# A change to a kernel

A Trainium2 kernel in Tile for eight cores. Each change is traced through the code before it is run; then its result is given, and at the end why.

## The inputs

From the reference program:

~~~python
kernel_name = 'mk_sandwich_d1_jaxref_r8_f4ca7e'
~~~

The reference program's inputs, by name, type and shape, before any split over the cores:

~~~text
L0_attn_x: bfloat16 [8, 512, 128]
L0_attn_w_q: bfloat16 [16, 64, 128]
L0_attn_w_k: bfloat16 [16, 64, 128]
L0_attn_w_v: bfloat16 [16, 64, 128]
L0_attn_w_o: bfloat16 [1024, 128]
L0_ffn_wqkv: bfloat16 [2, 128, 1536]
L0_ffn_q_scale: bfloat16 [2, 64]
L0_ffn_k_scale: bfloat16 [2, 64]
L0_ffn_wo: bfloat16 [2, 512, 128]
L0_ffn_ln_g: bfloat16 [2, 128]
L0_ffn_ln_b: bfloat16 [2, 128]
L0_ffn_w1: bfloat16 [2, 128, 682]
L0_ffn_b1: bfloat16 [2, 682]
L0_ffn_w2: bfloat16 [2, 341, 128]
L0_ffn_b2: bfloat16 [2, 128]
~~~

## The kernel

This version passes the check below.

~~~python
import math
import numpy as np
import ml_dtypes
import concourse.bass as bass
from concourse import mybir
BF = mybir.dt.bfloat16
F32 = mybir.dt.float32
AF = mybir.ActivationFunctionType
OP = mybir.AluOpType
AX = mybir.AxisListType
T = 512
HID = 341
SET_E = "natural_log_exp_and_others"
SET_G = "gelu_and_others"
def input_shard_spec():
    return {"L0_attn_x": (("core_a", "core_b", "hbm"), None, None)}
def _const_mats():
    eye = np.eye(128, dtype=np.float64)
    cen = eye - 1.0 / 128
    cl = cen.copy()
    cl[64:] = 0
    cu = cen.copy()
    cu[:64] = 0
    ones = np.full((128, 128), 1.0 / 128)
    blk = np.zeros((128, 2))
    blk[:64, 0] = 1
    blk[64:, 1] = 1
    key = np.arange(128)[:, None]
    q = np.arange(64)[None, :]
    ok = (key - q >= 0) & (key - q <= 64)
    m = np.where(ok, 0.0, -1e30)
    m_first = np.where(ok & (key >= 64), 0.0, -1e30)
    std = np.concatenate([m, m], axis=1)
    first = np.concatenate([m_first, m], axis=1)
    e64 = np.tile(np.eye(64), (2, 8))
    mt = np.tile(m.T, (2, 1))
    mtf = np.tile(m_first.T, (2, 1))
    caus = np.where(np.arange(128)[None, :] >= np.arange(128)[:, None], 0.0, -1e30)
    ct = [np.tile(caus[:, 64 * h:64 * h + 64].T, (2, 1)) for h in range(2)]
    a = np.concatenate([eye, cen, ones, blk, caus, ct[0], ct[1], e64], axis=1)
    b = np.concatenate([cl, cu, std, first, mt, mtf], axis=1)
    return a.astype(ml_dtypes.bfloat16), b.astype(ml_dtypes.bfloat16)
def _rope_tables():
    dh = 64
    half = np.arange(0, dh, 2, dtype=np.float32)
    inv = (1.0 / 10000.0 ** (half / dh)).astype(np.float32)
    t = np.arange(T, dtype=np.float32)
    fr = t[:, None] * inv[None, :]
    fr = np.concatenate([fr, fr], axis=-1).astype(np.float64)
    base = ((half + 0.4 * dh) / (1.4 * dh)).astype(np.float64)
    power = (t.astype(np.float64) - T // 2) / 32.0
    sc = base[None, :] ** power[:, None]
    sc = np.concatenate([sc, sc], axis=-1)
    sgn = np.where(np.arange(dh) < 32, -1.0, 1.0)
    a = np.stack([np.cos(fr) * sc, np.cos(fr) / sc], axis=1)
    b = np.stack([np.sin(fr) * sc * sgn, np.sin(fr) / sc * sgn], axis=1)
    a = a.reshape(4, 128, 2, 64).transpose(1, 0, 2, 3).reshape(128, 512)
    b = b.reshape(4, 128, 2, 64).transpose(1, 0, 2, 3).reshape(128, 512)
    return np.concatenate([a, b], axis=1).astype(np.float32)
def kernel(tc, ins, outs):
    nc = tc.nc
    PS = bass.MemoryType.PSUM
    x = ins["L0_attn_x"]
    out = outs[0]
    ca, cb = _const_mats()
    ca_d = nc.inline_tensor(ca, name="const_a")
    cb_d = nc.inline_tensor(cb, name="const_b")
    rope_d = nc.inline_tensor(_rope_tables(), name="const_rope")
    nosync = mybir.DependencyInfo(mybir.DependencyClass.NoSync, mybir.DependencyReason.DATA)
    with (
        tc.tile_pool(name="cst", bufs=1) as cst,
        tc.tile_pool(name="wk", bufs=4) as wk,
        tc.tile_pool(name="pp", bufs=6) as pp,
        tc.tile_pool(name="psA", bufs=4, space=PS) as psA,
        tc.tile_pool(name="psB", bufs=4, space=PS) as psB,
    ):
        phase = {"load": None, "insts": []}
        def new_phase(table):
            ld = nc.scalar.preload_act_table_set(table)
            for i in phase["insts"]:
                tc.add_manual_dep(ld.ins, i.ins.name, nosync, reason="table order")
            phase["load"], phase["insts"] = ld, [ld]
        def act(o, i, f, **kw):
            r = nc.scalar.activation(o, i, f, **kw)
            if phase["load"] is not None:
                tc.add_manual_dep(r.ins, phase["load"].ins.name, nosync, reason="table order")
            phase["insts"].append(r)
            return r
        banks = {"use": "m", "k": 0}
        mix = ("A" * 4 + "B" * 4)
        def M(name="psm", shape=(128, 512), dt=F32):
            w = banks["use"]
            if w == "m":
                w = mix[banks["k"] % 8]
                banks["k"] += 3
            return (psA if w == "A" else psB).tile(list(shape), dt, name=name, tag=w)
        xT = cst.tile([128, T], BF, name="xT")
        wT = [cst.tile([128, 1024], BF, name=f"w{i}T") for i in range(3)]
        cat = cst.tile([128, ca_d.shape[1]], BF, name="cat")
        cbt = cst.tile([128, cb_d.shape[1]], BF, name="cbt")
        rope = cst.tile([128, 2, 4, 2, 64], F32, name="rope")
        nc.scalar.dma_start(out=cat[:], in_=ca_d[:, :])
        nc.sync.dma_start_transpose(out=xT[:].unsqueeze(1), in_=x[0])
        for wt, nm in zip(wT, ("L0_attn_w_q", "L0_attn_w_k", "L0_attn_w_v")):
            nc.sync.dma_start_transpose(out=wt[:].unsqueeze(1), in_=ins[nm][:, :, :].flatten_outer_dims())
        new_phase(SET_E)
        eye = cat[:, 0:128]
        cen = cat[:, 128:256]
        ones = cat[:, 256:384]
        blk = cat[:, 384:386]
        caus = cat[:, 386:514]
        caus_t = [cat[:, 514:642], cat[:, 642:770]]
        e64 = cat[:, 770:1282]
        cen_l = cbt[:, 0:128]
        cen_u = cbt[:, 128:256]
        m_std = cbt[:, 256:384]
        m_first = cbt[:, 384:512]
        mask_t = cbt[:, 512:640]
        mask_tf = cbt[:, 640:768]
        wqkv = cst.tile([128, 2, 1536], BF, name="wqkv")
        qk_s = cst.tile([128, 2, 2, 64], BF, name="qk_s")
        wo1 = cst.tile([128, 8, 128], BF, name="wo1")
        wo = cst.tile([128, 2, 4, 128], BF, name="wo")
        w1 = cst.tile([128, 2, 2 * HID], BF, name="w1")
        w2 = cst.tile([128, 2, 3, 128], BF, name="w2")
        b1r = cst.tile([1, 2, 2 * HID], BF, name="b1r")
        vecs = cst.tile([128, 3, 2], BF, name="vecs")
        w1g = cst.tile([128, 2, 6, 128], BF, name="w1g")
        b1f = cst.tile([128, 2, 6], F32, name="b1f")
        one1 = cst.tile([1, 1], BF, name="one1")
        V1 = cst.tile([128, 4, 16, 65], BF, name="V1")
        VO = cst.tile([128, 2, 4, 8, 65], BF, name="VO")
        VE = cst.tile([128, 2, 4, 8, 65], BF, name="VE")
        QK = cst.tile([128, 2, 8, 64 + T], BF, name="QK")
        OTL = cst.tile([128, 2, 4, T], BF, name="OTL")
        UT = cst.tile([128, 2, 3, T], BF, name="UT")
        XS = [cst.tile([128, T + 1], BF, name=f"XS{i}") for i in range(4)]
        mhalf = cst.tile([128, 2], F32, name="mhalf")
        nc.vector.memset(mhalf[:], -0.5)
        eps = cst.tile([128, 1], F32, name="eps")
        lnb = cst.tile([128, 1], F32, name="lnb")
        nc.vector.memset(eps[:], 1e-5)
        nc.vector.memset(lnb[:], 0.5 * 17 * math.log(2.0))
        nc.gpsimd.memset(V1[:, :, :, 64:65], 1.0)
        nc.gpsimd.memset(w2[64:128, :, 2], 0.0)
        for t_ in XS:
            nc.gpsimd.memset(t_[:], 0.0)
        nc.vector.memset(b1f[:], 0.0)
        nc.vector.memset(one1[:], 1.0)
        nc.vector.memset(w1g[:, :, 2:6:3, 85:128], 0.0)
        sp = nc.sync.dma_start
        sp(out=wo1[:], in_=ins["L0_attn_w_o"][:, :].rearrange("(k p) d -> p k d", p=128))
        sp(out=wqkv[:, 0], in_=ins["L0_ffn_wqkv"][0])
        sp(out=cbt[:], in_=cb_d[:, :])
        sp(out=rope[:].rearrange("p a b c d -> p (a b c d)"), in_=rope_d[:, :])
        for i, nm in enumerate(("L0_ffn_q_scale", "L0_ffn_k_scale")):
            sp(out=qk_s[:, :, i, :], in_=ins[nm][:, :].partition_broadcast(128))
        with nc.allow_non_contiguous_dma(reason="small vectors"):
            sp(out=wo[:], in_=ins["L0_ffn_wo"][:, :, :].rearrange("l (k p) d -> p l k d", p=128))
            for i, nm in enumerate(("L0_ffn_ln_g", "L0_ffn_ln_b", "L0_ffn_b2")):
                sp(out=vecs[:, i, :], in_=ins[nm][:, :].rearrange("l p -> p l"), allow_slow_non_contiguous=True)
            sp(out=w1[:], in_=ins["L0_ffn_w1"][:, :, :].rearrange("l c n -> c l n"))
            sp(out=b1r[:], in_=ins["L0_ffn_b1"][:, :].unsqueeze(0))
            for l in range(2):
                sp(out=w2[:, l, 0:2], in_=ins["L0_ffn_w2"][l][0:256].rearrange("(k p) d -> p k d", p=128))
            sp(out=w2[:85, :, 2], in_=ins["L0_ffn_w2"][:, 256:341].rearrange("l p d -> p l d"))
            sp(out=wqkv[:, 1], in_=ins["L0_ffn_wqkv"][1])
        def ln_rs(dps, n):
            sq = wk.tile([128, 256], BF, name="lnsq")
            nc.scalar.activation(sq[:, :n], dps, AF.Square)
            vps = M("varps")
            nc.tensor.matmul(vps[:, :n], lhsT=ones, rhs=sq[:, :n], start=True, stop=True)
            rs = wk.tile([128, 256], F32, name="lnrs")
            act(rs[:, :n], vps[:, :n], AF.Ln, bias=eps[:])
            act(rs[:, :n], rs[:, :n], AF.Exp, scale=-0.5)
            return rs
        xn = cst.tile([128, T], BF, name="xn")
        QT = cst.tile([128, 8, T], BF, name="QT")
        KT = cst.tile([128, 8, T], BF, name="KT")
        OT = cst.tile([128, 8, T], BF, name="OT")
        RL = cst.tile([128, 16 + 16, 4], F32, name="RL")
        x1 = cst.tile([128, T], BF, name="x1")
        x1n = cst.tile([128, 4, 128], BF, name="x1n")
        vecf = cst.tile([128, 3, 2], F32, name="vecf")
        wo1c = cst.tile([128, 8, 128], BF, name="wo1c")
        wsum = cst.tile([128, 8], F32, name="wsum")
        tabA = cst.tile([128, 2, 4, 2, 64], BF, name="tabA")
        tabB = cst.tile([128, 2, 4, 2, 64], BF, name="tabB")
        w2c = cst.tile([128, 3, 128], BF, name="w2c")
        w2s = cst.tile([128, 3], F32, name="w2s")
        mine = [cst.tile([128, 256 + h], BF, name=f"mine{h}") for h in range(2)]
        every = [cst.tile([128, 8, 256 + h], BF, name=f"every{h}") for h in range(2)]
        okc = cst.tile([128, 2], F32, name="okc")
        anyf = cst.tile([1, 1], F32, name="anyf")
        anyi = cst.tile([1, 1], mybir.dt.int32, name="anyi")
        st = {"proj": [0, 0], "att": [0] * 4, "step": [0] * 4, "prep": 0}
        def project(h):
            while h and st["proj"][0] < 2:
                yield
            c0 = 256 * h
            cs = slice(c0, c0 + 256)
            dps = M("xps")
            nc.tensor.matmul(dps[:, :256], lhsT=cen, rhs=xT[:, cs], start=True, stop=True)
            rs = ln_rs(dps[:, :256], 256)
            nc.vector.tensor_tensor(xn[:, cs], dps[:, :256], rs[:, :256], OP.mult)
            yield
            k = h
            for qd in range(4):
                for dst, w in ((QT, wT[0]), (KT, wT[1])):
                    ps = M("qkps")
                    p3 = ps[:].rearrange("p (a t) -> p a t", a=2)
                    for i in range(2):
                        p = 2 * qd + i
                        nc.tensor.matmul(p3[:, i, :], lhsT=w[:, p * 128:(p + 1) * 128], rhs=xn[:, cs], start=True, stop=True)
                    k += 1
                    if k % 2 == 0:
                        nc.scalar.activation(dst[:, 2 * qd:2 * qd + 2, cs], p3, AF.Copy)
                    else:
                        nc.vector.tensor_copy(dst[:, 2 * qd:2 * qd + 2, cs], p3)
                if qd % 2 == 0:
                    i = qd // 2
                    for c in (2 * h, 2 * h + 1):
                        ps = M("vps")
                        nc.tensor.matmul(ps[:], lhsT=xn[:, c * 128:(c + 1) * 128], rhs=wT[2][:, i * 512:(i + 1) * 512], start=True, stop=True)
                        src = ps[:].rearrange("p (b d) -> p b d", d=64)
                        if c % 2 == 0:
                            nc.scalar.activation(V1[:, c, 8 * i:8 * i + 8, 0:64], src, AF.Copy)
                        else:
                            nc.vector.tensor_copy(V1[:, c, 8 * i:8 * i + 8, 0:64], src)
                st["proj"][h] = qd + 1
                yield
        def norm_O(O, idx, on):
            o3 = O[:, 0:260].rearrange("p (b d) -> p b d", d=65)
            rl = RL[:, idx, :]
            nc.vector.reciprocal(rl.unsqueeze(2), o3[:, :, 64:65])
            nc.vector.tensor_tensor(
                on.rearrange("p (b d) -> p b d", d=64), o3[:, :, 0:64],
                rl.unsqueeze(2).to_broadcast([128, 4, 64]), OP.mult,
            )
        def transposed(on, n):
            tp = M("otps", (128, n, 128), BF)
            for i in range(n):
                nc.tensor.transpose(tp[:, i, :], on[:, i * 128:(i + 1) * 128], eye)
            return tp
        def row_max_attn(c, qd):
            nm = wk.tile([128, 4], BF, name="nm")
            n = (c + 1) * 128
            for hl in range(4):
                r0 = (hl % 2) * 64
                p = 2 * qd + hl // 2
                s = M("Sn")
                nc.tensor.matmul(s[:, 0:n], lhsT=QT[r0:r0 + 64, p, c * 128:n], rhs=KT[r0:r0 + 64, p, 0:n], start=True, stop=False, skip_group_check=True)
                nc.tensor.matmul(s[:, c * 128:n], lhsT=caus, rhs=eye, start=False, stop=True, skip_group_check=True)
                mx = wk.tile([128, 1], F32, name="mx")
                nc.vector.tensor_reduce(mx[:], s[:, 0:n], AX.X, OP.max)
                nc.vector.tensor_scalar(nm[:, hl:hl + 1], mx[:], -1.0, None, OP.mult)
            return nm
        def row_max_local(l, u, i):
            nm = wk.tile([128, 4], BF, name="nml")
            for h in range(4):
                r0 = (h % 2) * 64
                s = M("Sn")
                nc.tensor.matmul(s[:, 0:128], lhsT=(m_first if u == 0 else m_std), rhs=eye, start=True, stop=False, skip_group_check=True)
                for w in range(2):
                    q0 = u * 128 + w * 64
                    nc.tensor.matmul(
                        s[w * 64:w * 64 + 64, 0:128],
                        lhsT=QK[r0:r0 + 64, l, 4 * i + h // 2, 64 + q0:128 + q0],
                        rhs=QK[r0:r0 + 64, l, 4 * i + 2 + h // 2, q0:q0 + 128],
                        start=False, stop=True, skip_group_check=True,
                    )
                mx = wk.tile([128, 1], F32, name="mx")
                nc.vector.tensor_reduce(mx[:], s[:, 0:128], AX.X, OP.max)
                nc.vector.tensor_scalar(nm[:, h:h + 1], mx[:], -1.0, None, OP.mult)
            return nm
        safe = False
        quads = [(c, qd) for c in range(4) for qd in range(4)]
        def attn_lane():
            while quads:
                c, qd = quads.pop(0)
                while st["proj"][0] <= qd or (c >= 2 and st["proj"][1] <= qd):
                    yield
                cs = slice(c * 128, (c + 1) * 128)
                blocks = list(range(c, -1, -1))
                groups = [blocks[i:i + 2] for i in range(0, len(blocks), 2)]
                Ps = []
                if safe:
                    nm = row_max_attn(c, qd)
                for g in groups:
                    S = [M("Se"), M("So")]
                    n = len(g)
                    if g[0] == c:
                        for hf in range(2):
                            for par in range(2):
                                r = slice(64 * par, 64 * par + 64)
                                nc.tensor.matmul(
                                    S[par][:, 0:256].rearrange("p (j h q) -> p j h q", j=2, h=2)[:, :, hf],
                                    lhsT=caus_t[hf][r, :], rhs=e64[r, 0:128].rearrange("p (j q) -> p j q", j=2),
                                    start=(hf == 0), stop=False, skip_group_check=True,
                                )
                    for bi, kb in enumerate(g):
                        for j in range(2):
                            for par in range(2):
                                r0 = par * 64
                                nc.tensor.matmul(
                                    S[par][:, (bi * 2 + j) * 128:(bi * 2 + j + 1) * 128],
                                    lhsT=KT[r0:r0 + 64, 2 * qd + j, kb * 128:(kb + 1) * 128],
                                    rhs=QT[r0:r0 + 64, 2 * qd + j, cs],
                                    start=(g[0] != c and bi == 0 and j == 0), stop=True,
                                    skip_group_check=True,
                                )
                                if safe:
                                    nc.tensor.matmul(
                                        S[par][:, (bi * 2 + j) * 128:(bi * 2 + j + 1) * 128],
                                        lhsT=nm[:, 2 * j + par:2 * j + par + 1].to_broadcast([128, 128]), rhs=eye,
                                        start=False, stop=True, skip_group_check=True,
                                    )
                    P = pp.tile([128, 2, 2, 2, 128], BF, name="P")
                    for par in range(2):
                        act(P[:, par, 0:n].rearrange("p b j q -> p (b j q)"), S[par][:, 0:n * 256], AF.Exp, scale=0.125)
                    Ps.append((g, P))
                    yield
                O = M("O")
                order = [(kb, bi, P) for g, P in Ps for bi, kb in enumerate(g)]
                order = order[1:] + order[:1]
                for ki, (kb, bi, P) in enumerate(order):
                    for j in range(2):
                        for par in range(2):
                            hl = 2 * j + par
                            nc.tensor.matmul(
                                O[:, hl * 65:hl * 65 + 65],
                                lhsT=P[:, par, bi, j, :],
                                rhs=V1[:, kb, 4 * qd + hl, :],
                                start=(ki == 0 and hl == 0), stop=(ki == len(order) - 1),
                                skip_group_check=True,
                            )
                on = wk.tile([128, 256], BF, name="on")
                norm_O(O, 4 * c + qd, on[:])
                yield
                tp = transposed(on, 2)
                nc.vector.tensor_copy(OT[:, 2 * qd:2 * qd + 2, cs], tp[:])
                st["att"][c] += 1
                yield
        def prep_tab(l):
            nc.gpsimd.tensor_tensor(tabA[:, l], rope[:, 0], qk_s[:, l].unsqueeze(1).to_broadcast([128, 4, 2, 64]), OP.mult)
            for hf in range(2):
                o = 32 * hf
                s2 = qk_s[:, l, :, 32 - o:64 - o].unsqueeze(1).to_broadcast([128, 4, 2, 32])
                nc.gpsimd.tensor_tensor(tabB[:, l, :, :, o:o + 32], rope[:, 1, :, :, o:o + 32], s2, OP.mult)
        def prep_ffn(l):
            if l == 0:
                nc.vector.tensor_copy(vecf[:], vecs[:])
            for ag in range(2):
                dst = w1g[:, l, 3 * ag:3 * ag + 3].rearrange("p a b -> p (a b)")[:, 0:HID]
                nc.gpsimd.tensor_scalar(dst, w1[:, l, ag * HID:(ag + 1) * HID], vecf[:, 0, l:l + 1], None, OP.mult)
            bps = M("b1ps")
            for ag in range(2):
                for ci, r in enumerate((128, 128, 85)):
                    k = 3 * ag + ci
                    o = ag * HID + ci * 128
                    nc.tensor.matmul(bps[:r, k:k + 1], lhsT=w1[:, l, o:o + r], rhs=vecs[:, 1, l:l + 1], start=True, stop=False)
                    nc.tensor.matmul(bps[:r, k:k + 1], lhsT=b1r[0:1, l, o:o + r], rhs=one1[:], start=False, stop=True)
            for c, r in ((slice(0, 2), 128), (slice(2, 3), 85)):
                v = slice(None)
                nc.vector.tensor_copy(b1f[:r, l].rearrange("p (g c) -> p g c", c=3)[:, v, c], bps[:r, 0:6].rearrange("p (g c) -> p g c", c=3)[:, v, c])
            yield
        def prep():
            while st["proj"][1] < 2:
                yield
            nc.gpsimd.memset(VO[:, :, :, :, 64:65], 1.0)
            nc.gpsimd.memset(VE[0:64, :, 0], 0.0)
            nc.gpsimd.memset(QK[:, :, :, 0:64], 0.0)
            nc.vector.tensor_reduce(wsum[:], wo1[:], AX.X, OP.add)
            nc.vector.tensor_scalar(wsum[:], wsum[:], 1.0 / 128, None, OP.mult)
            yield
            nc.gpsimd.tensor_tensor(wo1c[:], wo1[:], wsum[:].unsqueeze(2).to_broadcast([128, 8, 128]), OP.subtract)
            prep_tab(0)
            st["prep0"] = 1
            while st["att"][2] < 2:
                yield
            yield from prep_ffn(0)
            st["prep"] = 1
            yield from prep_ffn(1)
            prep_tab(1)
            st["prep"] = 2
            nc.vector.tensor_reduce(w2s[:], w2[:, 1], AX.X, OP.add)
            nc.vector.tensor_scalar(w2s[:], w2s[:], 1.0 / 128, None, OP.mult)
            yield
            nc.gpsimd.tensor_tensor(w2c[:], w2[:, 1], w2s[:].unsqueeze(2).to_broadcast([128, 3, 128]), OP.subtract)
            st["w2c"] = 1
            yield
        def x1n_lane():
            for u in range(4):
                while st["step"][u] < 4:
                    yield
                x1p = M("x1p", (128, 128), BF)
                h, j = divmod(u, 2)
                while st["step"][2 * h + 1] < 4:
                    yield
                nc.tensor.transpose(x1p[:], x1[:, 256 * h + j:256 * h + 256:2], eye)
                nc.vector.tensor_copy(x1n[:, u], x1p[:])
                yield
        def skew(dst, u, f, n=128):
            for hp in range(2):
                r = slice(64 * hp, 64 * hp + 64)
                k = slice(u * 128 + hp, u * 128 + hp + n)
                f(dst[r, k], r, k)
        def resid1(u):
            cs = slice(u * 128, (u + 1) * 128)
            n = 128
            ap = M("aps")
            for p in range(8):
                nc.tensor.matmul(ap[:, :n], lhsT=wo1c[:, p, :], rhs=OT[:, p, cs], start=(p == 0), stop=(p == 7))
            rs = ln_rs(ap[:, :n], n)
            t1 = wk.tile([128, 128], BF, name="t1")
            nc.vector.tensor_tensor(t1[:], ap[:, :n], rs[:, :n], OP.mult)
            nc.vector.tensor_tensor(x1[:, cs], t1[:], xT[:, cs], OP.add)
            yield
            dps = M("dps")
            nc.tensor.matmul(dps[:, :n], lhsT=cen, rhs=x1[:, cs], start=True, stop=True)
            rs = ln_rs(dps[:, :n], n)
            skew(XS[0], u, lambda o, r, k: nc.vector.tensor_tensor(o, dps[r, :n], rs[r, :n], OP.mult))
            yield
        def local_attn(l, u, X, XA):
            c0 = u * 128
            cs = slice(c0, c0 + 128)
            SQ = wk.tile([128, 8, 128], BF, name="SQ")
            for i in range(2):
                sqp = M("sqp")
                for b in range(4):
                    col = (b // 2) * 512 + (2 * i + b % 2) * 128
                    nc.tensor.matmul(sqp[:, b * 128:(b + 1) * 128], lhsT=wqkv[:, l, col:col + 128], rhs=X[:, cs], start=True, stop=True)
                nc.scalar.activation(SQ[:, 4 * i:4 * i + 4].rearrange("p a t -> p (a t)"), sqp[:], AF.Square)
            yield
            ssp = M("ssp")
            for b in range(8):
                nc.tensor.matmul(ssp[:, 2 * b:2 * b + 2], lhsT=SQ[:, b, :], rhs=blk, start=True, stop=True)
            rn = wk.tile([128, 16], F32, name="rn")
            nc.vector.tensor_scalar(rn[:], ssp[:, 0:16], 1e-24, None, OP.max)
            while l == 1 and u < 2 and (0, 1) not in gated:
                yield True
            act(rn[:], rn[:], AF.Ln, scale=float(2 ** 17))
            act(rn[:], rn[:], AF.Exp, scale=-0.5, bias=lnb[:])
            yield
            ms = []
            for i in range(2):
                qp = M("qp")
                for a in range(2):
                    col = a * 512 + 256 * i
                    nc.tensor.matmul(qp[:, 256 * a:256 * a + 256], lhsT=X[:, cs], rhs=wqkv[:, l, col:col + 256], start=True, stop=True)
                qn = wk.tile([128, 8, 64], BF, name="qn")
                nc.vector.tensor_tensor(qn[:], qp[:].rearrange("p (a d) -> p a d", d=64), rn[:, 8 * i:8 * i + 8].unsqueeze(2).to_broadcast([128, 8, 64]), OP.mult)
                q4 = qn[:].rearrange("p (a h) d -> p a h d", a=2)
                m1 = wk.tile([128, 2, 4, 64], BF, name="m1")
                m2 = wk.tile([128, 2, 4, 64], BF, name="m2")
                nc.gpsimd.tensor_tensor(m1[:], q4, tabA[:, l, u].unsqueeze(2).to_broadcast([128, 2, 4, 64]), OP.mult)
                for hf in range(2):
                    o = 32 * hf
                    nc.vector.tensor_tensor(m2[:, :, :, o:o + 32], q4[:, :, :, 32 - o:64 - o], tabB[:, l, u, :, o:o + 32].unsqueeze(2).to_broadcast([128, 2, 4, 32]), OP.mult)
                ms.append((m1, m2))
                if i == 0:
                    vp = M("vp")
                    nc.tensor.matmul(vp[:], lhsT=X[:, cs], rhs=wqkv[:, l, 1024:1536], start=True, stop=True)
                    nc.scalar.activation(VO[:, l, u, :, 0:64], vp[:].rearrange("p (h d) -> p h d", d=64), AF.Copy)
                    nc.sync.dma_start(out=VE[64:128, l, u], in_=VO[0:64, l, u])
                    if u < 3:
                        nc.sync.dma_start(out=VE[0:64, l, u + 1], in_=VO[64:128, l, u])
                    yield
            yield
            on = wk.tile([128, 512], BF, name="onl")
            def scores(i):
                tp = M("tp")
                m1f = ms[i][0][:].rearrange("p a h d -> p (a h d)")
                m2f = ms[i][1][:].rearrange("p a h d -> p (a h d)")
                for b in range(4):
                    s = slice(b * 128, (b + 1) * 128)
                    nc.tensor.matmul(tp[:, s], lhsT=m1f[:, s], rhs=eye, start=True, stop=False)
                    nc.tensor.matmul(tp[:, s], lhsT=m2f[:, s], rhs=eye, start=False, stop=True)
                nc.scalar.activation(QK[:, l, 4 * i:4 * i + 4, 64 + c0:64 + c0 + 128], tp[:].rearrange("p (b t) -> p b t", b=4), AF.Copy)
            def softmax(i):
                P = pp.tile([128, 2, 2, 2, 64], BF, name="PL", bufs=4)
                if safe:
                    nm = row_max_local(l, u, i)
                S = [M("Se"), M("So")]
                if u:
                    for par in range(2):
                        r = slice(64 * par, 64 * par + 64)
                        nc.tensor.matmul(S[par][:, 0:256], lhsT=mask_t[r, :], rhs=e64[r, 0:256], start=True, stop=False, skip_group_check=True)
                else:
                    for w, mk in enumerate((mask_tf, mask_t)):
                        for par in range(2):
                            r = slice(64 * par, 64 * par + 64)
                            nc.tensor.matmul(
                                S[par][:, 0:256].rearrange("p (j w q) -> p j w q", j=2, w=2)[:, :, w],
                                lhsT=mk[r, :], rhs=e64[r, 0:128].rearrange("p (j q) -> p j q", j=2),
                                start=(w == 0), stop=False, skip_group_check=True,
                            )
                for j in range(2):
                    for w in range(2):
                        for par in range(2):
                            r0 = par * 64
                            q0 = c0 + w * 64
                            nc.tensor.matmul(
                                S[par][:, (j * 2 + w) * 64:(j * 2 + w + 1) * 64],
                                lhsT=QK[r0:r0 + 64, l, 4 * i + 2 + j, q0:q0 + 128],
                                rhs=QK[r0:r0 + 64, l, 4 * i + j, 64 + q0:128 + q0],
                                start=False, stop=True, skip_group_check=True,
                            )
                if safe:
                    for j in range(2):
                        for par in range(2):
                            nc.tensor.matmul(
                                S[par][:, j * 128:(j + 1) * 128],
                                lhsT=nm[:, 2 * j + par:2 * j + par + 1].to_broadcast([128, 128]), rhs=eye,
                                start=False, stop=True, skip_group_check=True,
                            )
                for par in range(2):
                    act(P[:, par].rearrange("p j w q -> p (j w q)"), S[par][:, 0:256], AF.Exp, scale=8.0)
                return P
            def values(i, P):
                O = M("OL")
                for w in (1, 0):
                    for j in range(2):
                        for par in range(2):
                            hl = 2 * j + par
                            nc.tensor.matmul(
                                O[w * 64:(w + 1) * 64, hl * 65:hl * 65 + 65],
                                lhsT=P[:, par, j, w, :],
                                rhs=(VO if w else VE)[:, l, u, 4 * i + hl, :],
                                start=(hl == 0), stop=True, skip_group_check=True,
                            )
                norm_O(O, 16 + 8 * l + 2 * u + i, on[:, i * 256:(i + 1) * 256])
            scores(0)
            yield
            P0 = softmax(0)
            scores(1)
            yield
            values(0, P0)
            P1 = softmax(1)
            yield
            values(1, P1)
            yield
            t4 = transposed(on, 4)
            nc.vector.tensor_copy(OTL[:, l, :, cs], t4[:])
            yield
            yp = M("yp")
            n = 128
            for p in range(4):
                nc.tensor.matmul(yp[:, :n], lhsT=wo[:, l, p, :], rhs=OTL[:, l, p, cs], start=(p == 0), stop=(p == 3))
            skew(XA, u, lambda o, r, k: nc.vector.tensor_tensor(o, yp[r, :n], X[r, k], OP.add))
            yield
        def ffn_norm(l, h, XA, hn):
            dps = M("fps")
            nc.tensor.matmul(dps[:, :256], lhsT=cen, rhs=XA[:, 256 * h:256 * h + 256], start=True, stop=True)
            rs = ln_rs(dps[:, :256], 256)
            nc.vector.tensor_tensor(hn[:], dps[:, :256], rs[:], OP.mult)
        def ffn_gate(l, h, hn):
            for ci in range(3):
                p = M("gp")
                for ag in (1, 0):
                    nc.tensor.matmul(p[:, 256 * ag:256 * ag + 256], lhsT=w1g[:, l, 3 * ag + ci], rhs=hn[:], start=True, stop=True)
                g = wk.tile([128, 256], BF, name="g")
                act(g[:], p[:, 256:512], AF.Gelu, bias=b1f[:, l, 3 + ci:4 + ci])
                nc.vector.scalar_tensor_tensor(UT[:, l, ci, 256 * h:256 * h + 256], p[:, 0:256], b1f[:, l, ci:ci + 1], g[:], OP.add, OP.mult)
        def ffn_out(h, XA, XN):
            n = 256
            yp = M("y2")
            for ci in range(3):
                nc.tensor.matmul(yp[:, :n], lhsT=w2[:, 0, ci, :], rhs=UT[:, 0, ci, 256 * h:256 * h + 256], start=(ci == 0), stop=(ci == 2))
            skew(XN, 2 * h, lambda o, r, k: nc.vector.scalar_tensor_tensor(o, yp[r, :n], vecf[r, 2, 0:1], XA[r, k], OP.add, OP.add), n)
        XB = cst.tile([128, T + 1], BF, name="XB")
        nc.gpsimd.memset(XB[:], 0.0)
        hns = {}
        fins = {}
        def gates(pairs):
            last = pairs[-1][0] == 1
            if last:
                banks["use"] = "m"
                for _, h in pairs:
                    final_base(h)
            new_phase(SET_G)
            for l, h in pairs:
                ffn_gate(l, h, hns[l, h])
            if not last:
                new_phase(SET_E)
        def final_base(h):
            b0 = 256 * h
            fins[h] = fp = M("fp")
            for j in range(2):
                o = fp[:, j * 128:(j + 1) * 128]
                nc.tensor.matmul(o, lhsT=XB[:, b0 + j:b0 + 256:2], rhs=cen_l, start=(j == 0), stop=False, skip_group_check=True)
                nc.tensor.matmul(o, lhsT=XB[:, b0 + 1 + j:b0 + 257:2], rhs=cen_u, start=False, stop=False, skip_group_check=True)
        def final(h):
            b0 = 256 * h
            fp = fins[h]
            var = wk.tile([128, 2], F32, name="fvar")
            for ci in range(3):
                for j in range(2):
                    nc.tensor.matmul(fp[:, j * 128:(j + 1) * 128], lhsT=UT[:, 1, ci, b0 + j:b0 + 256:2], rhs=w2c[:, ci, :], start=False, stop=(ci == 2), skip_group_check=True)
            for j in range(2):
                scr = wk.tile([128, 128], BF, name="scr")
                nc.scalar.activation(scr[:], fp[:, j * 128:(j + 1) * 128], AF.Square, scale=float(128 ** -0.5), accum_out=var[:, j:j + 1])
            nc.gpsimd.tensor_scalar(var[:], var[:], 1e-5, None, OP.add)
            nc.gpsimd.tensor_tensor(var[:], var[:], mhalf[:], OP.pow)
            for j in range(2):
                s = slice(j * 128, (j + 1) * 128)
                nc.vector.scalar_tensor_tensor(mine[h][:, s], fp[:, s], var[:, j:j + 1], x1n[:, 2 * h + j, :], OP.mult, OP.add)
        def send():
            with tc.collective(replica_groups=[list(range(8))], shared_outs=[every[0][:], every[1][:]], sems=2) as cc:
                for h in range(2):
                    cc.remote_dma_broadcast_einops(every[h][:], mine[h][:], remote_sem=cc.sems[h], repeat="R p f -> S p R f")
                for h in range(2):
                    cc.wait_inc(cc.sems[h], 16, acquire=[every[h][:]])
            for h, eng in enumerate((nc.sync, nc.scalar)):
                eng.dma_start(out=out[:, 256 * h:256 * h + 256, :].rearrange("r (p j) d -> p r j d", j=2), in_=every[h][:, :, 0:256].rearrange("p r (j d) -> p r j d", j=2))
        def range_check(i, lo, hi):
            rl = RL[:, lo:hi].rearrange("p a b -> p (a b)")
            ok = wk.tile([128, 128], F32, name="ok", bufs=1)[:, 0:(hi - lo) * 4]
            nc.vector.tensor_scalar(ok, rl, 1e-30, None, OP.is_gt)
            nc.vector.scalar_tensor_tensor(ok, rl, 1e30, ok, OP.is_lt, OP.mult)
            nc.vector.tensor_reduce(okc[:, i:i + 1], ok, AX.X, OP.min)
        def flag_lane():
            while not {(1, 0), (1, 1), (0, 2), (0, 3)} <= ready:
                yield
            range_check(0, 0, 28)
            while not {(1, 2), (1, 3)} <= ready:
                yield
            range_check(1, 28, 32)
            bad = wk.tile([128, 1], BF, name="bad")
            nc.vector.tensor_tensor(okc[:, 0:1], okc[:, 0:1], okc[:, 1:2], OP.mult)
            nc.vector.tensor_scalar(bad[:], okc[:, 0:1], -1.0, 1.0, OP.mult, OP.add)
            bp = M("bp")
            nc.tensor.matmul(bp[:, 0:1], lhsT=ones, rhs=bad[:], start=True, stop=True)
            nc.vector.tensor_copy(mine[1][:, 256:257], bp[:, 0:1])
            st["flag"] = 1
        def tile_lane(u):
            while st["att"][u] < 4 or "prep0" not in st:
                yield
            yield from resid1(u)
            for l in range(2):
                X, XA = XS[2 * l], XS[2 * l + 1]
                yield from local_attn(l, u, X, XA)
                while st["prep"] < l + 1:
                    yield
                if l == 1:
                    skew(XB, u, lambda o, r, k: nc.gpsimd.tensor_scalar(o, XA[r, k], vecf[r, 2, 1:2], None, OP.add))
                if u % 2:
                    hn = wk.tile([128, 256], BF, name="hn")
                    hns[l, u // 2] = hn
                    ffn_norm(l, u // 2, XA, hn)
                ready.add((l, u))
                yield
                while (l, u // 2) not in gated:
                    yield True
                if l == 0:
                    if u % 2 == 0:
                        ffn_out(u // 2, XA, XS[2])
                        fed.add(u // 2)
                    while u // 2 not in fed:
                        yield True
                yield
        ready, gated, fed = set(), set(), set()
        def gate_lane():
            todo = [(0, 0), (0, 1), (1, 0), (1, 1)]
            while todo:
                pairs = [(l, h) for l, h in todo if {(l, 2 * h), (l, 2 * h + 1)} <= ready]
                if pairs and (pairs[-1][0] == 0 or (len(pairs) == 2 and "flag" in st and "w2c" in st)):
                    gates(pairs)
                    gated.update(pairs)
                    todo = [p for p in todo if p not in gated]
                yield
        def out_lane():
            while not {(1, 0), (1, 1)} <= gated or "w2c" not in st or "flag" not in st:
                yield
            for h in range(2):
                final(h)
                yield
            send()
        def run(lanes):
            live = list(lanes)
            rounds = 0
            while live:
                rounds += 1
                assert rounds < 2000, st
                for w, g in list(live):
                    lead = st["step"][0] < 10 ** 6 or st["step"][1] < 10 ** 6
                    if w == "att":
                        banks["use"] = "A" if st["att"][0] == 4 and "prep0" in st else "m"
                    elif w == "lead":
                        banks["use"] = "B"
                    elif w == "trail":
                        banks["use"] = "A" if lead else "m"
                    else:
                        banks["use"] = "B" if lead else "m"
                    try:
                        next(g)
                    except StopIteration:
                        live.remove((w, g))
        def counted(u):
            g = tile_lane(u)
            turn = 0
            while True:
                if u and st["step"][u - 1] <= st["step"][u]:
                    yield
                    continue
                before = st["att"][u]
                turn += 1
                if u < 2 and (quads and turn % 6):
                    yield
                    continue
                try:
                    r = next(g)
                except StopIteration:
                    st["step"][u] = 10 ** 6
                    return
                if before == 4 and not r:
                    st["step"][u] += 1
                yield
        def lanes():
            return [("att", attn_lane()) for _ in range(6)], [("lead" if u < 2 else "trail", counted(u)) for u in range(4)]
        att, tiles = lanes()
        run([("att", project(0))] + att + [("att", project(1))] + tiles + [("", g) for g in (gate_lane(), out_lane(), prep(), x1n_lane(), flag_lane())])
        nc.vector.tensor_reduce(anyf[:], every[1][0:1, :, 256:257].rearrange("p r f -> p (r f)"), AX.X, OP.max)
        nc.vector.tensor_scalar(anyi[:], anyf[:], 0.0, None, OP.is_gt)
        redo = nc.values_load(anyi[:], min_val=0, max_val=1, skip_runtime_bounds_check_because="the value is the result of is_gt")
        with tc.If(redo > 0):
            safe = True
            phase["load"], phase["insts"] = None, []
            new_phase(SET_E)
            quads.extend((c, qd) for c in range(4) for qd in range(4))
            st["att"], st["step"] = [0] * 4, [0] * 4
            ready.clear()
            gated.clear()
            fed.clear()
            att, tiles = lanes()
            run(att[:2] + tiles + [("", gate_lane()), ("", x1n_lane())])
            banks["use"] = "m"
            for h in range(2):
                final(h)
            send()
~~~

## The check

Each version is built for the chip and then run in the instruction-level simulator with its race detector on. The run must end, and the outputs must be finite and agree with the reference within bounds. A version can fail by a data race, a semaphore race, a deadlock, NaN or inf, wrong values, a read of memory that it has not written, or a refusal by the build. The simulator fills memory that was never written with NaN and refuses most reads of bytes that still belong to an earlier tile. Tile gives a tile its slot at its first write; tiles of one tag take their slots in the order in which the code first writes them, while other ready work may be reordered; a deadlock over slots is found when the kernel is built.

## Change 1, to the kernel above

~~~diff
--- before.py
+++ after.py
@@ -554,6 +554,23 @@
             nc.tensor.matmul(dps[:, :256], lhsT=cen, rhs=XA[:, 256 * h:256 * h + 256], start=True, stop=True)
             rs = ln_rs(dps[:, :256], 256)
             nc.vector.tensor_tensor(hn[:], dps[:, :256], rs[:], OP.mult)
+        def ffn_norm_pow(h, XA, hn):
+            dps = M("fps")
+            nc.tensor.matmul(dps[:, :256], lhsT=cen, rhs=XA[:, 256 * h:256 * h + 256], start=True, stop=True)
+            sq = wk.tile([128, 256], BF, name="lnsq")
+            nc.scalar.activation(sq[:], dps[:, :256], AF.Square)
+            vps = M("varps")
+            for j in range(2):
+                nc.tensor.matmul(vps[:, j:j + 1], lhsT=sq[:, 128 * j:128 * j + 128], rhs=ones[:, 0:1], start=True, stop=True)
+            v = wk.tile([128, 2], F32, name="lnv")
+            nc.vector.tensor_scalar(v[:], vps[:, 0:2], 1e-5, None, OP.add)
+            nc.gpsimd.tensor_tensor(v[:], v[:], mhalf[:], OP.pow)
+            dg = wk.tile([128, 2, 128], BF, name="lndg", bufs=1)
+            rps = M("rps")
+            for j in range(2):
+                nc.vector.tensor_scalar(dg[:, j], eye, v[:, j:j + 1], 128.0, OP.mult, OP.mult)
+                nc.tensor.matmul(rps[:, 128 * j:128 * j + 128], lhsT=ones, rhs=dg[:, j], start=True, stop=True)
+            nc.vector.tensor_tensor(hn[:], dps[:, :256], rps[:, :256], OP.mult)
         def ffn_gate(l, h, hn):
             for ci in range(3):
                 p = M("gp")
@@ -643,11 +660,15 @@
                 while st["prep"] < l + 1:
                     yield
                 if l == 1:
-                    skew(XB, u, lambda o, r, k: nc.gpsimd.tensor_scalar(o, XA[r, k], vecf[r, 2, 1:2], None, OP.add))
+                    eng = nc.gpsimd if u < 2 else nc.vector
+                    skew(XB, u, lambda o, r, k: eng.tensor_scalar(o, XA[r, k], vecf[r, 2, 1:2], None, OP.add))
                 if u % 2:
                     hn = wk.tile([128, 256], BF, name="hn")
                     hns[l, u // 2] = hn
-                    ffn_norm(l, u // 2, XA, hn)
+                    if (l, u) == (1, 3):
+                        ffn_norm_pow(u // 2, XA, hn)
+                    else:
+                        ffn_norm(l, u // 2, XA, hn)
                 ready.add((l, u))
                 yield
                 while (l, u // 2) not in gated:
~~~

### Trace

1. Hunk 1 adds `ffn_norm_pow(h, XA, hn)`. It makes three PSUM tiles through `M` ("fps", "varps", "rps"), reuses wk tag "lnsq", and adds wk tags "lnv" [128,2] F32 (4 buffers) and "lndg" [128,2,128] BF (1 buffer). It reads `cen`, `ones`, `eye`, `mhalf` and `XA`, and writes `hn`. Hunk 2 first picks `eng`, GpSimd for u < 2 and VectorE for u = 2, 3, for the `XB` skew at l = 1. It then calls the new function for (l, u) = (1, 3) only. No explicit semaphore is touched.

2. First writers. `mhalf` is filled by `nc.vector.memset(mhalf[:], -0.5)` at the start, shape [128,2], and `v` is [128,2], so the pow operands match. `eye` and `ones` are slices of `cat`, loaded by the first DMA. `XA` columns 256..511 for h = 1 come from the skews of u = 2 and u = 3. Column 256 with r = 64..127 is outside u = 2's skew, because hp = 1 starts at 257; u = 1's skew covers it, as its hp = 1 range is 129..256. `counted` keeps tile u behind tile u − 1, so all were issued earlier and Tile's tracking orders the reads. This closes.

3. Statistics by hand. `dps[:, :256]` is the centred matrix, channels by tokens. For j = 0, `lhsT=sq[:, 0:128]` and `rhs=ones[:, 0:1]` give out[t, 0] = sum over channels of sq/128, the variance of token t on partition t. For j = 1, columns 128..255 go to column 1. Each output is [128,1], matching `vps[:, j:j + 1]`.

4. Does the second `start=True` in the same bank spoil column 0? The Trainium skill's PSUM page says the first-matmul flag clears bits over the bank, not data. Column 0 is a finished group of one matmul, so nothing accumulates onto it later. It stays readable, and the same holds for the two halves of `rps`.

5. `tensor_scalar(v[:], vps[:, 0:2], 1e-5, None, OP.add)` has one PSUM input and an SBUF output on VectorE. The pow runs on GpSimd with `v` and `mhalf`, both SBUF, so GpSimd does not touch PSUM. The VectorE-to-GpSimd-to-VectorE chain through `v` is an ordinary tile dependency that Tile waits for.

6. `dg[:, j] = eye * v[:, j] * 128` has a pointer scalar in F32 and an immediate, with all partitions starting at 0. The product `ones.T @ dg[:, j]` is (1/128) · 128 · rs[t] for every output partition m, so `rps[m, 128j + t]` = rs of token 128j + t. The factors 128 and 1/128 are exact in bf16; rs itself is rounded to bf16, a relative error of a few thousandths at most, comparable with the bf16 storage of `hn`. The mathematics is right.

7. Slots. Could three tiles of one PSUM tag block each other? u = 3 is "trail", so it draws on "A" (4 slots) or on the mix. `dps` is held to the end, `vps` is freed after the add, and `rps` is the third. Other lanes finish reading their PSUM tiles within the step that makes them. `fins` tiles are made only in `gates` once (1, 1) is complete, after this call. Three of four is enough, and the order of first writes is dps, vps, rps, which is also the order of need. No cycle appears. For "lndg" with one buffer, one call occurs in the main run and one inside the `If`, so there is no overlap. SBUF growth is under 1 KiB for lndg and lnv even with padding, against a total estimated near 196 KiB of about 208 usable.

8. Table order. `Square` is issued without `act`, as in `ln_rs`. No Ln or Exp remains for (1, 3), so no activation there needs a phase link. `gates` still waits for `ready` to hold both halves, and `ready.add` is reached as before. This closes.

9. `eng` in the lambda is bound when the lambda runs. `skew` runs it at once, before any yield, so it names the right engine. VectorE takes `XA` bf16 and `vecf` F32 as a pointer scalar, with start partitions 0 or 64 equal across operands. `vecf` was written in `prep_ffn(0)`, before `st["prep"]` reached 1.

10. The last line: `nc.vector.tensor_tensor(hn[:], dps[:, :256], rps[:, :256], OP.mult)`. Where do the two inputs live? `dps` is `M("fps")` and `rps` is `M("rps")`; `M` allocates only from `psA` or `psB`, both `space=PS`. So both tensor inputs are PSUM. Does the older `ffn_norm` do so? There `rs` is a wk tile in SBUF. Other pairs, such as `p[:, 0:256]` with `g` in `ffn_gate` and `fp` with `x1n` in `final`, also hold one PSUM tensor each.

11. The Trainium skill's PSUM page states that a VectorE instruction may take at most one tensor input from PSUM, and that the chip reads the second as zeros with no error. `rps` is a [128,256] tensor, not a pointer scalar, so the exception does not cover it. No copy of `rps` or `dps` into SBUF stands between. The operand combination breaks a hardware rule on every schedule, since the instruction is emitted in the main run unconditionally. Whether the builder or only the values show it is not on the printed lines. Executed as the chip does it, `hn` for tokens 256..511 would be zero, and the layer-2 gate for that half would come from biases alone.

12. Weighing: the dependencies, slots, shapes and arithmetic close. The one certain fault is the two-PSUM-input `tensor_tensor`. A check of operands at build meets it first, so refusal is the forecast; wrong values for the second half are next if nothing checks it.

Verdict before the run: the build refuses it (chance of passing: 19 in 100).

### Result

The version was refused by the build.

~~~text
AssertionError: tensor_tensor: in0 and in1 cannot both be in PSUM; an instruction reads at most one non-scalar input from PSUM (copy one to SBUF first)
~~~

## Trying a fix

Steps 10 and 11 found this fault: the refusal's in0 and in1 are `dps[:, :256]` and `rps[:, :256]` in the last line of `ffn_norm_pow`, both PSUM tiles from `M`. A repair has to put one into SBUF first; `rps` is copied in F32 to tag "lnrs", the tile that `ln_rs` already fills, so the pow path stays.

~~~diff
--- before.py
+++ after.py
@@ -571,5 +571,7 @@
                 nc.vector.tensor_scalar(dg[:, j], eye, v[:, j:j + 1], 128.0, OP.mult, OP.mult)
                 nc.tensor.matmul(rps[:, 128 * j:128 * j + 128], lhsT=ones, rhs=dg[:, j], start=True, stop=True)
-            nc.vector.tensor_tensor(hn[:], dps[:, :256], rps[:, :256], OP.mult)
+            rs = wk.tile([128, 256], F32, name="lnrs")
+            nc.vector.tensor_copy(rs[:], rps[:, :256])
+            nc.vector.tensor_tensor(hn[:], dps[:, :256], rs[:], OP.mult)
         def ffn_gate(l, h, hn):
             for ci in range(3):
~~~

The multiply now reads `dps` from PSUM and `rs` from SBUF, as `ffn_norm` does. The copy has one PSUM input, and tag "lnrs" with its four buffers exists already at this size, so no space is added by the patch. What remains at risk is what the refusal hid: the SBUF total with "lndg" and "lnv", the slots of the PSUM tags with three tiles live in one call, and the bf16 rounding of the diagonal. Steps 3, 6 and 7 hold on a second reading, so a pass is likely. Chance of passing: 83 in 100.

The patched version passed the check.

The run confirms that the product is accepted with one PSUM input and the values agree; the patched version was not run on a chip. The patch cures the fault, keeping the pow path and adding one VectorE copy; the product gives up reading `rps` directly. The forecast's "Steps 3, 6 and 7 hold on a second reading" is false for step 7: `x1n_lane` may yield between making `x1p` and reading it.

## Why change 1 failed

The rule is on the Trainium skill's PSUM page, and the build applies it as well: a VectorE instruction takes at most one tensor input from PSUM, with an exception for pointer scalars that a full tensor does not meet. Before the change, `ffn_norm` served (1, 3) too and multiplied `dps` by a `wk` tile in SBUF, so its product had one PSUM input.

On a chip. The build refuses this version, so no program exists and nothing reaches a chip.

The trace in hindsight. The forecast of a refusal was right, by the real cause. Steps 10 and 11 decided it.

One sentence of step 7 is too broad: not every other lane reads its PSUM tile within the step that makes it, because `x1n_lane` calls `M("x1p", (128, 128), BF)` before a loop that may yield. This is harmless, since the tile takes its slot at its first write, and the transpose and the copy follow that loop in one step. Recounted: "lnv" and "lndg" add about 640 bytes with padding, within step 7's bound; u = 1's second skew covers columns 129 to 256, as step 2 says.

Step 11 left open whether the builder checks operand placement, and step 12 forecast a refusal on that guess; the message settles it. The patched version keeps the other additions, so its run agrees with steps 3 to 6, 8 and 9. It also exercises step 7's slot argument: `dps` is still held until the product, while `vps` and `rps` are made, and the kernel builds without a deadlock over slots.

To carry over. When a VectorE instruction with two tensor inputs gets an operand from PSUM where an SBUF tile stood before, trace each tensor input to its pool and confirm that at most one is in PSUM; a pointer scalar does not count.
